# A change to a kernel

A Trainium2 kernel in raw Bass. Each change is traced through the code before it is run; then its result is given, and at the end why.

## The inputs

From the reference program:

~~~python
kernel_name = 'mk_rec_standalone_d1_rec_r8_8636de'
_drawn_inputs = setup_inputs
def setup_inputs(seed: int=0):
    np.random.seed(seed)
    _w = jnp.asarray
    def _rec_inputs():
        import jax
        import jax.numpy as jnp
        _rk = jax.random.key(seed)
        r_bottom_output = -0.000185639 + 0.999941 * jax.random.normal(jax.random.fold_in(_rk, 1), (2048, 27, 128), jnp.float32)
        return r_bottom_output
    r_bottom_output = _rec_inputs()
    def _L0_rec_setup():
        import jax, jax.numpy as jnp
        import numpy as np
        BATCH, NUM_INPUTS, EMB = (4096, 27, 128)
        TOP_SIZES = [1024, 1024, 512, 256, 1]
        INPUT_DIMS = NUM_INPUTS * (NUM_INPUTS - 1) // 2 + EMB + 1
        _TRIL_R, _TRIL_C = np.tril_indices(NUM_INPUTS, k=-1)
        key = jax.random.key(seed)
        ks = jax.random.split(key, 12)
        inp = {'bottom_output': jax.random.normal(ks[0], (BATCH, NUM_INPUTS, EMB), jnp.float32)}
        dims = [INPUT_DIMS] + TOP_SIZES
        for i in range(5):
            fan_in, fan_out = (dims[i], dims[i + 1])
            W = jax.random.normal(ks[1 + 2 * i], (fan_out, fan_in), jnp.float32) * np.sqrt(2.0 / (fan_in + fan_out))
            b = jax.random.normal(ks[2 + 2 * i], (fan_out,), jnp.float32) * np.sqrt(1.0 / fan_out)
            if i == 0:
                W = W.at[:, -1].set(0.0)
            inp[f'W{i}'] = W
            inp[f'b{i}'] = b
        return inp
    _L0_rec_all = _L0_rec_setup()
    _L0_rec_in = {k: v for k, v in _L0_rec_all.items() if k in ('W0', 'b0', 'W1', 'b1', 'W2', 'b2', 'W3', 'b3', 'W4', 'b4')}
    del _L0_rec_all
    return {'r_bottom_output': r_bottom_output, 'L0_rec_W0': _L0_rec_in['W0'], 'L0_rec_b0': _L0_rec_in['b0'], 'L0_rec_W1': _L0_rec_in['W1'], 'L0_rec_b1': _L0_rec_in['b1'], 'L0_rec_W2': _L0_rec_in['W2'], 'L0_rec_b2': _L0_rec_in['b2'], 'L0_rec_W3': _L0_rec_in['W3'], 'L0_rec_b3': _L0_rec_in['b3'], 'L0_rec_W4': _L0_rec_in['W4'], 'L0_rec_b4': _L0_rec_in['b4']}
def setup_inputs(seed=0):
    import zlib
    import numpy as np
    out = dict(_drawn_inputs(seed))
    spreads = {}
    factors = {'L0_rec_b0': 8.0, 'L0_rec_b1': 8.0, 'L0_rec_b2': 4.431}
    for name, (base, spread) in spreads.items():
        noise = np.random.default_rng([zlib.crc32(name.encode()), seed]).standard_normal(out[name].shape)
        drawn = base * np.exp(spread * noise) if base else spread * noise
        out[name] = jnp.asarray(drawn.astype(out[name].dtype))
    for name, factor in factors.items():
        out[name] = (out[name] * factor).astype(out[name].dtype)
    return out
~~~

## The kernel

This version passes the check below. Parts that the changes do not touch are left out, as marked.

~~~python
import numpy as np
import concourse.bass as bass
from concourse import mybir
from contextlib import ExitStack
BATCH, INPUTS, EMB = 2048, 27, 128
SIZES = [1024, 1024, 512, 256]
P = 128
CHUNK = 512
CHUNKS = BATCH // CHUNK
SUB = 128
SUBS = CHUNK // SUB
GROUP = 4
QUAD = P // GROUP
SLICE_GROUPS = 8
HALF_GROUPS = SLICE_GROUPS // 2
SCOLS = SLICE_GROUPS * GROUP * INPUTS
EVEN = INPUTS + INPUTS % 2
GCOLS = GROUP * EVEN
BANK = 512
SLICES_SUB = SUB // (GROUP * SLICE_GROUPS)
SLICES = SUBS * SLICES_SUB
HALVES = 2 * SLICES
APART = (INPUTS - 1) // 2
PAIR_TILES = 3
M_TILE = INPUTS // PAIR_TILES
PAIRS_TILE = M_TILE * APART
KT0 = 1 + PAIR_TILES
ZERO_ROW = PAIRS_TILE
XSLOTS = 4
KT1, KT2, KT3 = SIZES[0] // P, SIZES[1] // P, SIZES[2] // P
MT0, MT1, MT2, MT3 = (s // P for s in SIZES)
TILES = MT0 + MT1 + MT2 + MT3
# ... lines 33 to 39 stand in the diff
    rows[0] = np.arange(EMB)
    for t in range(PAIR_TILES):
        for i in range(PAIRS_TILE):
            m, k = M_TILE * t + i // APART, 1 + i % APART
            flat = (INPUTS + 1) * m + k
            if m == INPUTS - 1:
                r, c = k - 1, k + APART
            else:
                r, c = flat // INPUTS, flat % INPUTS
            hi, lo = max(r, c), min(r, c)
            rows[1 + t, i] = EMB + hi * (hi - 1) // 2 + lo
    rows[KT0 - 1, ZERO_ROW] = EMB + INPUTS * (INPUTS - 1) // 2
    return rows
def rec_program(nc, x_t, x0_t, w0, w1, w2, w3, w4, biases, b4, out):
# ... lines 54 to 57 left out
    with ctx:
        def sb(name, shape, dt=f32):
            return ctx.enter_context(nc.sbuf_tensor(name, shape, dt))
        def sem(name):
            return ctx.enter_context(nc.semaphore(name))
        with nc.sbuf_tensor("w0raw", [P, KT0, SIZES[0]], f32) as w0raw, \
                nc.sbuf_tensor("w2raw", [P, KT2 * SIZES[2]], f32) as w2raw, \
                nc.sbuf_tensor("w3raw", [P, KT3 * SIZES[3]], f32) as w3raw:
            pass
        w0l, w2l = sb("w0l", [P, KT0, SIZES[0]], f32r), sb("w2l", [P, KT2 * SIZES[2]], f32r)
        w3l = sb("w3l", [P, KT3 * SIZES[3]], f32r)
        w0h, w2h = sb("w0h", [P, KT0, SIZES[0]], f32r), sb("w2h", [P, KT2 * SIZES[2]], f32r)
        w3h = sb("w3h", [P, KT3 * SIZES[3]], f32r)
        w1s = sb("w1s", [P, 2, 2, KT1 * P], f32r)
        w1_parts = nc.dram_tensor("w1_parts", [MT1, P, 2, KT1 * P], f32, kind="Internal").ap()
        w4raw = sb("w4raw", [P, MT3, 1])
        w4s = sb("w4s", [P, MT3, 2], f32r)
        stage = sb("stage", [P, 2, LOAD])
        bias = sb("bias", [P, MT0 + MT1 + MT2 + MT3])
        bias4 = sb("bias4", [P, 1])
        ident = sb("ident", [P, P])
        xraw = sb("xraw", [P, XSLOTS, SCOLS])
        with nc.sbuf_tensor("xpad", [P, 2 * XSLOTS, SLICE_GROUPS * GROUP, QUAD], f32) as xpad:
            pass
        xs = sb("xs", [P, XSLOTS, 2, SLICE_GROUPS * GROUP, QUAD], f32r)
        x0raw = sb("x0raw", [P, CHUNK])
        grams2 = sb("grams2", [P, 2, SLICE_GROUPS, 2, INPUTS])
        grams = sb("grams", [P, SUB // GROUP, INPUTS])
        turned = sb("turned", [P, INPUTS, QUAD])
        sums = sb("sums", [P, INPUTS * INPUTS + APART])
        pairs = sb("pairs", [P, PAIR_TILES * PAIRS_TILE])
        featH, featL = sb("featH", [P, KT0, CHUNK], f32r), sb("featL", [P, KT0, CHUNK], f32r)
        h1h, h1l = sb("h1h", [P, MT0, CHUNK], f32r), sb("h1l", [P, MT0, CHUNK], f32r)
        h2h, h2l = sb("h2h", [P, 2, CHUNK], f32r), sb("h2l", [P, 2, CHUNK], f32r)
        act_out = sb("act_out", [P, 2, CHUNK])
        ysum = sb("ysum", [P, SUBS])
        y = sb("y", [P, CHUNKS * SUBS])
        H3 = MT0 - MT2
        work = ctx.enter_context(nc.psum_tensor("work", [P, 2, BANK], f32))
# ... lines 97 to 110 stand in the diff
        xpad_done = sem("xpad_done")
        xh_done, xl_done = sem("xh_done"), sem("xl_done")
        gram_done, grams_out, half_sums = sem("gram_done"), sem("grams_out"), sem("half_sums")
        turned_done, sums_done, pairs_done = sem("turned_done"), sem("sums_done"), sem("pairs_done")
        pairs_t, pairs_hi, pairs_lo = sem("pairs_t"), sem("pairs_hi"), sem("pairs_lo")
        dense_hi, dense_done = sem("dense_hi"), sem("dense_done")
        left_done, left_relu = sem("left_done"), sem("left_relu")
        left_hi, left_split = sem("left_hi"), sem("left_split")
        tile_done, relu_done = sem("tile_done"), sem("relu_done")
        hi_done, split_done = sem("hi_done"), sem("split_done")
        logits_done, ysum_done, y_done, out_done = sem("logits_done"), sem("ysum_done"), sem("y_done"), sem("out_done")
        def ge(eng, s, value):
            if not (isinstance(value, int) and value <= 0):
                eng.wait_ge(s, value)
        def at_first(c):
# ... lines 126 to 136 stand in the diff
            return 16 * (m // 2 + 1)
        def refilled(c, m):
            return 16 * (MT1 // 2 * (c - 1) + m // 2 + 1)
        EARLY = 2
        def nth(c, layer, m, more=True):
            if layer == 0 and m < EARLY:
                return m if at_first(c) else TILES * c + (m - EARLY if m == 0 else m)
            first = {0: 0, 1: MT0, 2: MT0 + MT1, 3: MT0 + MT1 + MT2 + (1 if more else 0)}
            return TILES * c + first[layer] + m
        def slot(layer, m, more=True):
            return nth(0, layer, m, more) % 2 if (layer, m) != (0, 1) else 1
# ... lines 148 to 172 stand in the diff
        LEFT_AFTER = SLICES - LEFT_AT
        def columns(c):
            return RIGHT if at_first(c) else slice(0, CHUNK)
        AHEAD = XSLOTS - 1
        def loads_at(m):
            return range(2 * m + 2 * XSLOTS + 2, min(2 * m + 2 * XSLOTS + 4, SLICES))
        def pair_bank(first):
            return acc[:, 2, :] if first else gps[:, 0, :]
        def first_banks(p):
            return acc[:, 0:2, :] if p % 2 else gps[:, :, :]
# ... lines 183 to 189 stand in the diff
                for step in range(step, step + steps):
                    if step in half_at:
                        on_half(half_at[step])
                    if step in turn_at:
                        on_turn(turn_at[step])
                step += 1
            for m in range(EARLY, MT0):
                passed(KT0)
                on_tile(0, m)
            for m in range(MT1):
                passed(KT1)
                on_tile(1, m)
                if m:
                    passed(MT2)
                after_tile(m)
            passed(MT2)
        @block.sync
        def _(sp):
            def load_x(g, p):
                n = SLICES * g + p
                if isinstance(g, int) and n < SLICES + XSLOTS:
                    ge(sp, xpad_done, n - XSLOTS + 1)
                elif p < XSLOTS:
                    sp.wait_ge(gram_done, 2 * (n - XSLOTS + 1))
                else:
                    sp.wait_ge(xl_done, parts(g, p - XSLOTS))
                sp.dma_start(xraw[:, p % XSLOTS, :], x_t[n, :, :]).then_inc(x_in[p % XSLOTS], 16)
            def load_x0(g):
                ge(sp, dense_done, g)
# ... lines 219 to 257 stand in the diff
                for m in range(MT1):
                    if c == 0:
                        keep_w1(m)
                        if m + 2 < MT1:
                            load_w1(m + 2)
                    elif m + 2 < MT1:
                        refill_w1(c, m + 2)
                    for p in loads_at(m) if more else []:
                        load_x(c + 1, p)
                    if later and m == 0:
                        load_x0(c + 2)
                if later:
                    for p in range(XSLOTS):
                        load_x(c + 2, p)
            for c in range(CHUNKS):
                body(c)
            sp.wait_ge(y_done, CHUNKS)
            sp.dma_start(out, y[:, :]).then_inc(out_done, 16)
            sp.wait_ge(out_done, 16)
        @block.gpsimd
        def _(pool):
            pool.memset(ident[:, :], 0.0).then_inc(ident_zero, 1)
# ... lines 280 to 305 stand in the diff
                n = HALVES * g + h
                act.wait_ge(gram_done, n + 1)
                if h % 2 == 0 and h >= 4:
                    act.wait_ge(half_sums, SLICES * (g - 1) + h // 2 - 1)
                at = h % 2 * HALF_GROUPS
                for q in range(GROUP):
                    rows = slice(q * QUAD, (q + 1) * QUAD)
                    src = gps[rows].rearrange("p b (g w) -> p (b g) w", w=2 * P)[:, :, 0:2 * GCOLS]
                    src = src.rearrange("p g (t c) -> p g t c", c=GCOLS)
                    last = act.activation(grams2[rows, h // 2 % 2, at:at + HALF_GROUPS, :, :],
                                          src[:, :, :, q * EVEN:q * EVEN + INPUTS], ACT.Copy)
                last.then_inc(grams_out, 1)
            def first_from_psum(p):
                act.wait_ge(gram_done, 2 * (p + 1))
                s = p // SLICES_SUB
                if p % SLICES_SUB == 0:
                    ge(act, turned_done, s - 1)
                at = p % SLICES_SUB * SLICE_GROUPS
                for q in range(GROUP):
                    rows = slice(q * QUAD, (q + 1) * QUAD)
                    src = first_banks(p)[rows, :, 0:HALF_GROUPS * GROUP * INPUTS]
                    src = src.rearrange("p b (g c) -> p b g c", c=GROUP * INPUTS)
                    dst = first_grams(s)[rows, at:at + SLICE_GROUPS, :].rearrange("p (b g) n -> p b g n", b=2)
                    last = act.activation(dst, src[:, :, :, q * INPUTS:(q + 1) * INPUTS], ACT.Copy)
                last.then_inc(grams_out, 2)
            def pairs_hi_part(g, s, first=False):
                act.wait_ge(pairs_t, SUBS * g + s + 1)
                dst = featH[0:PAIRS_TILE, 1:KT0, s * SUB:(s + 1) * SUB]
                src = pair_bank(first)[0:PAIRS_TILE, 0:PAIR_TILES * SUB].rearrange("p (t b) -> p t b", b=SUB)
                act.activation(dst, src, ACT.Copy).then_inc(pairs_hi, 1)
            def relu(c, layer, m, bank, more=True):
                n, row = nth(c, layer, m, more), [0, MT0, MT0 + MT1, MT0 + MT1 + MT2][layer] + m
                act.wait_ge(tile_done, n + 1)
                ge(act, split_done, n - 1)
                cols = columns(c) if layer == 0 else slice(0, CHUNK)
                act.activation(act_out[:, slot(layer, m, more), cols], bank[:, cols], ACT.Relu,
                               bias=bias[:, row:row + 1]).then_inc(relu_done, 1)
            def relu_left(m):
                act.wait_ge(left_done, m + 1)
                ge(act, left_split, m - 1)
                act.activation(act_out[:, m % 2, LEFT], work[:, m % 2, LEFT], ACT.Relu, bias=bias[:, m:m + 1])\
                   .then_inc(left_relu, 1)
# ... lines 348 to 384 stand in the diff
                        grams_from_psum(c + 1, h)
                def on_turn(s):
                    if more:
# ... lines 388 to 399 stand in the diff
                    relu(c + 1, 0, 0, work[:, 0, :])
                for m in range(MT3):
                    relu(c, 3, m, acc[:, m, :], more)
                if more:
# ... lines 404 to 409 stand in the diff
        def _(dve):
            for i in range(XSLOTS):
                dve.memset(xpad[:, 2 * i:2 * i + 2, :, INPUTS:], 0.0).then_inc(xpads_zero, 1)
            def input_parts(g, p):
                n = SLICES * g + p
                hi, lo = xs[:, p % XSLOTS, 0, :, 0:INPUTS], xs[:, p % XSLOTS, 1, :, 0:INPUTS]
                dve.wait_ge(x_in[p % XSLOTS], 16 * (SLICES // XSLOTS * g + p // XSLOTS + 1))
                ge(dve, gram_done, 2 * (n - XSLOTS + 1))
                dve.tensor_copy(hi, by_sample(xraw, p)).then_inc(xh_done, 1)
                dve.wait_ge(xh_done, parts(g, p))
                dve.tensor_tensor(lo, by_sample(xraw, p), hi.bitcast(f32), ALU.subtract).then_inc(xl_done, 1)
            def dense_parts(g):
# ... lines 422 to 424 left out
                dve.tensor_tensor(featL[:, 0, :], x0raw[:, :], featH[:, 0, :].bitcast(f32), ALU.subtract)\
                   .then_inc(dense_done, 1)
            def half_sum(g, p):
                n = SLICES * g + p
                dve.wait_ge(grams_out, 2 * (n + 1))
                ge(dve, turned_done, SUBS * g + p // SLICES_SUB)
                at = p % SLICES_SUB * SLICE_GROUPS
# ... lines 432 to 434 left out
            def choose_pairs(n):
# ... lines 436 to 438 left out
                once = bass.AP(v.tensor, v.offset, [v.ap[0], (INPUTS + 1, INPUTS), (1, APART)])
                dve.tensor_copy(pairs[:, :].rearrange("p (m k) -> p m k", k=APART), once).then_inc(pairs_done, 1)
            def first_pairs(s):
                dve.wait_ge(grams_out, 2 * SLICES_SUB * (s + 1))
# ... lines 443 to 446 left out
                dve.tensor_copy(sums[:, 0:INPUTS * INPUTS].rearrange("p (i j) -> p i j", j=INPUTS),
                                turned[:, :, 0:INPUTS]).then_inc(sums_done, 1)
                v = turned[:, 0, 0:APART]
                above = bass.AP(v.tensor, v.offset + APART + 1, [v.ap[0], (QUAD + 1, APART)])
                dve.tensor_copy(sums[:, INPUTS * INPUTS:], above).then_inc(sums_done, 1)
                choose_pairs(s)
            def pair_products(g, s):
                n = SUBS * g + s
                dve.wait_ge(half_sums, SLICES_SUB * (n + 1 - SUBS))
# ... lines 456 to 465 left out
                dve.tensor_tensor(sums[:, INPUTS * INPUTS:], above, below, ALU.add).then_inc(sums_done, 1)
                choose_pairs(n)
            def half_point(g, h):
                p = h // 2
                if h % 2 == 0:
                    if p + AHEAD < SLICES:
                        input_parts(g, p + AHEAD)
                else:
                    half_sum(g, p)
                    if p % SLICES_SUB == SLICES_SUB - 1:
                        pair_products(g, p // SLICES_SUB)
            def pairs_lo_part(g, s, first=False):
                dve.wait_ge(pairs_hi, SUBS * g + s + 1)
                at = slice(s * SUB, (s + 1) * SUB)
                src = pair_bank(first)[0:PAIRS_TILE, 0:PAIR_TILES * SUB].rearrange("p (t b) -> p t b", b=SUB)
                dve.tensor_tensor(featL[0:PAIRS_TILE, 1:KT0, at], src, featH[0:PAIRS_TILE, 1:KT0, at].bitcast(f32),
                                  ALU.subtract).then_inc(pairs_lo, 1)
            def split(c, layer, m, hi, lo, more=True):
                n, cols = nth(c, layer, m, more), columns(c) if layer == 0 else slice(0, CHUNK)
                full, hi, lo = act_out[:, slot(layer, m, more), cols], hi[:, cols], lo[:, cols]
                dve.wait_ge(relu_done, n + 1)
                dve.tensor_copy(hi, full).then_inc(hi_done, 1)
                dve.wait_ge(hi_done, n + 1)
                dve.tensor_tensor(lo, full, hi.bitcast(f32), ALU.subtract).then_inc(split_done, 1)
            def answers(c):
                dve.wait_ge(logits_done, c + 1)
                dve.tensor_reduce(ysum[:, :], acc[:, 3, 0:2 * SUBS].rearrange("p (s t) -> p s t", t=2),
                                  mybir.AxisListType.X, ALU.add).then_inc(ysum_done, 1)
                dve.wait_ge(ysum_done, c + 1)
                dve.tensor_scalar(y[:, c * SUBS:(c + 1) * SUBS], ysum[:, :], bias4[:, 0:1], None, ALU.add)\
                   .then_inc(y_done, 1)
            def split_left(m):
                full, hi, lo = act_out[:, m % 2, LEFT], h1h[:, m, LEFT], h1l[:, m, LEFT]
                dve.wait_ge(left_relu, m + 1)
# ... lines 500 to 505 stand in the diff
                dve.tensor_copy(xpad[:, p % (2 * XSLOTS), :, 0:INPUTS], by_sample(xraw, p)).then_inc(xpad_done, 1)
            dve.memset(featH[:, KT0 - 1, :].bitcast(f32), 0.0).then_inc(zero_done, 1)
            dve.memset(featL[:, KT0 - 1, :].bitcast(f32), 0.0).then_inc(zero_done, 1)
            dve.wait_ge(zero_done, 2)
# ... lines 510 to 518 stand in the diff
                if p > LEFT_AT:
                    split_left(p - LEFT_AT - 1)
                if p + PAD_AHEAD < SLICES:
# ... lines 522 to 537 stand in the diff
                        half_point(c + 1, h)
                def on_turn(s):
                    if more:
                        pairs_lo_part(c + 1, s)
                def on_tile(layer, m):
                    if layer == 0:
# ... lines 544 to 555 stand in the diff
                    split(c + 1, 0, 0, h1h[:, 0, :], h1l[:, 0, :])
                later = c + 2 < CHUNKS
                if later:
                    input_parts(c + 2, 0)
                for m in range(MT3):
                    split(c, 3, m, h2h[:, m, :], h2l[:, m, :], more)
                if later:
                    input_parts(c + 2, 1)
                if more:
                    split(c + 1, 0, 1, h1h[:, 1, :], h1l[:, 1, :])
                if later:
                    input_parts(c + 2, 2)
                if not more:
                    answers(c)
            for m in range(EARLY):
                split(0, 0, m, h1h[:, m, :], h1l[:, m, :])
            for c in range(CHUNKS):
                body(c, c + 1 < CHUNKS)
        @block.tensor
        def _(pe):
# ... lines 576 to 579 left out
            def first_gram(p):
                pe.wait_ge(xpad_done, p + 1)
                ge(pe, grams_out, 2 * (p - 1))
                for k in range(SLICE_GROUPS):
                    four = xpad[:, p % (2 * XSLOTS), k * GROUP:(k + 1) * GROUP, :]
                    at = k % HALF_GROUPS * GROUP * INPUTS
                    last = pe.matmul(first_banks(p)[:, k // HALF_GROUPS, at:at + GROUP * INPUTS],
                                     four.rearrange("p b n -> p (b n)"), four[:, :, 0:INPUTS], start=True, stop=True)
                last.then_inc(gram_done, 2)
            def gram_half(g, h, turned_before):
                n, p = HALVES * g + h, h // 2
                pe.wait_ge(xl_done, parts(g, p))
                pe.wait_ge(grams_out, n)
                pe.wait_ge(pairs_lo, SUBS * g + turned_before)
                for j in range(HALF_GROUPS):
                    k = h % 2 * HALF_GROUPS + j
                    four = slice(k * GROUP, (k + 1) * GROUP)
                    last = pe.matmul(gps[:, j // 2, j % 2 * 2 * P:j % 2 * 2 * P + 2 * GCOLS],
                                     xs[:, p % XSLOTS, 0, four, :].rearrange("p b n -> p (b n)"),
                                     xs[:, p % XSLOTS, :, four, 0:EVEN], start=True, stop=True)
                last.then_inc(gram_done, 1)
            def transpose_pairs(g, s, halves_before, first=False):
                pe.wait_ge(pairs_done, SUBS * g + s + 1)
                if first:
                    ge(pe, pairs_lo, s)
                else:
                    pe.wait_ge(grams_out, HALVES * g + halves_before)
                for t in range(PAIR_TILES):
                    last = pe.transpose(pair_bank(first)[0:PAIRS_TILE, t * SUB:(t + 1) * SUB],
                                        pairs[:, t * PAIRS_TILE:(t + 1) * PAIRS_TILE], ident[:, :])
                last.then_inc(pairs_t, 1)
            def layer0_products(m, samples, after_step=lambda: None):
                cols = slice(m * P, (m + 1) * P)
                for k in range(KT0):
                    rows = slice(0, P if k == 0 else PAIRS_TILE if k < KT0 - 1 else ZERO_ROW + 1)
                    last = product(work[:, m % 2, samples], w0h[rows, k, cols], w0l[rows, k, cols],
# ... lines 616 to 618 left out
                return last
            def layer0_left(m):
                if m == 0:
                    pe.wait_ge(w0_done, W0_LOADS)
                    pe.wait_ge(dense_done, 1)
                    pe.wait_ge(pairs_lo, SUBS // 2)
                ge(pe, left_relu, m - 1)
                layer0_products(m, LEFT).then_inc(left_done, 1)
            def layer0(c, m, after_step=lambda: None):
                if m == 0:
                    pe.wait_ge(dense_done, c + 1)
                    pe.wait_ge(pairs_lo, SUBS * (c + 1))
                if at_first(c) and m < EARLY:
                    pe.wait_ge(left_relu, MT0 - 1 + m)
                if m >= EARLY:
                    pe.wait_ge(relu_done, nth(c, 0, m) - 1)
                layer0_products(m, columns(c), after_step).then_inc(tile_done, 1)
# ... lines 636 to 642 stand in the diff
                if m == 0 and at_first(c):
                    pe.wait_ge(left_split, k + 1)
                if m == 0:
                    pe.wait_ge(split_done, nth(c, 0, max(k, EARLY)) + (k >= EARLY))
                cols = slice(k * P, (k + 1) * P)
                last = product(work[:, m % 2, :], w1s[:, m % 2, 0, cols], w1s[:, m % 2, 1, cols],
                               h1h[:, k, :], h1l[:, k, :], k == 0, k == KT1 - 1)
                if k == KT1 - 1:
# ... lines 651 to 656 stand in the diff
                                   k == 0, k == KT2 - 1)
                    if k == KT2 - 1:
                        last.then_inc(tile_done, 1)
                    after_step()
            def layer3(c, m):
                for k in range(KT3):
                    if m == 0:
                        pe.wait_ge(split_done, nth(c, 2, k) + 1)
                    cols = slice(k * SIZES[3] + m * P, k * SIZES[3] + (m + 1) * P)
                    last = product(acc[:, m, :], w3h[:, cols], w3l[:, cols], h1h[:, H3 + k, :], h1l[:, H3 + k, :],
                                   k == 0, k == KT3 - 1)
                last.then_inc(tile_done, 1)
            def layer4(c, more):
                pe.wait_ge(w4_done, 1)
                pe.wait_ge(split_done, nth(c, 3, MT3 - 1, more) + 1)
                for s in range(SUBS):
                    for k in range(MT3):
                        at = slice(s * SUB, (s + 1) * SUB)
                        dst = acc[:, 3, 2 * s:2 * s + 2]
                        pe.matmul(dst, h2h[:, k, at], w4s[:, k, :], start=k == 0, stop=False)
# ... lines 677 to 682 stand in the diff
                    transpose_pairs(0, (p - TRANSPOSE_AT) // SLICES_SUB, 0, True)
                if p >= LEFT_AT:
                    layer0_left(p - LEFT_AT)
            for m in range(LEFT_AFTER, MT0 - 1):
                layer0_left(m)
            transpose_pairs(0, SUBS - 1, 0, True)
            layer0_left(MT0 - 1)
# ... lines 690 to 702 stand in the diff
                for m in range(EARLY, MT0):
                    layer0(c, m, after_step)
                    after_step()
                    if c and m == EARLY:
                        layer4(c - 1, True)
                for m in range(MT1):
                    for k in range(KT1):
# ... lines 710 to 722 stand in the diff
                    layer0(c + 1, 1)
                else:
                    layer4(c, False)
            for c in range(CHUNKS):
                body(c, c + 1 < CHUNKS)
def kernel(**inputs):
# ... lines 729 to 731 left out
    W = [np.ascontiguousarray(inputs[f"L0_rec_W{i}"]) for i in range(5)]
    b = [np.ascontiguousarray(inputs[f"L0_rec_b{i}"]) for i in range(5)]
    xs = x.reshape(GROUP, QUAD, CHUNKS * SUBS, INPUTS, EMB)
    x_t = xs.transpose(2, 1, 0, 3, 4).reshape(CHUNKS * SLICES, SLICE_GROUPS * GROUP * INPUTS, EMB).transpose(0, 2, 1)
    x0_t = x[:, 0, :].reshape(P, CHUNKS, SUBS, EMB).transpose(1, 3, 2, 0).reshape(CHUNKS, EMB, CHUNK)
# ... lines 737 to 739 left out
    w1 = W[1].reshape(MT1, P, KT1, P).transpose(0, 3, 2, 1).reshape(MT1, P, KT1 * P)
    w2 = W[2].T.reshape(KT2, P, SIZES[2]).transpose(1, 0, 2).reshape(P, W2_LOADS, LOAD).transpose(1, 0, 2)
    w3 = W[3].T.reshape(KT3, P, SIZES[3]).transpose(1, 0, 2).reshape(P, KT3 * SIZES[3])
    w4 = W[4].reshape(MT3, P, 1).transpose(1, 0, 2)
    biases = np.concatenate([v.reshape(-1, P) for v in b[:4]]).T
# ... lines 745 to 749 left out
    args = [given("x_t", x_t), given("x0_t", x0_t), given("w0_t", w0), given("w1_t", w1), given("w2_t", w2),
            given("w3_t", w3), given("w4_t", w4), given("biases", biases), given("b4", b[4].reshape(1, 1))]
# ... lines 752 to 755 left out
~~~

## The check

Each version is built for the chip and then run in the instruction-level simulator with its race detector on. The run must end, and the outputs must be finite and agree with the reference within bounds. A version can fail by a data race, a semaphore race, a deadlock, NaN or inf, wrong values, a read of memory that it has not written, or a refusal by the build. The simulator fills memory that was never written with NaN and refuses most reads of bytes that still belong to an earlier tile.

## Change 1, to the kernel above

~~~diff
--- before.py
+++ after.py
@@ -33,7 +33,6 @@
 LOAD = 1024
 W0_LOADS = KT0
 W2_LOADS = KT2 * SIZES[2] // LOAD
-REST = W2_LOADS + 1
 assert SIZES[0] == KT1 * P == KT3 * SIZES[3] == LOAD and MT1 % 2 == 0 and SLICES % XSLOTS == 0
 def pair_features():
     rows = np.full((KT0, P), -1)
@@ -97,14 +96,17 @@
         acc = ctx.enter_context(nc.psum_tensor("acc", [P, 4, BANK], f32))
         gps = ctx.enter_context(nc.psum_tensor("gps", [P, 2, BANK], f32))
         small_in = sem("small_in")
-        w0_in, w23_in = [sem(f"w0_in{n}") for n in range(W0_LOADS)], [sem(f"w23_in{n}") for n in range(REST)]
+        w0_in = [sem(f"w0_in{n}") for n in range(W0_LOADS)]
+        w2_in, w3_in = [sem(f"w2_in{n}") for n in range(W2_LOADS)], sem("w3_in")
         w_in = [sem(f"w_in{i}") for i in range(2)]
         x_in = [sem(f"x_in{i}") for i in range(XSLOTS)]
         x0_in = sem("x0_in")
         ident_zero, ident_done, zero_done = sem("ident_zero"), sem("ident_done"), sem("zero_done")
         xpads_zero, pads_done = sem("xpads_zero"), sem("pads_done")
         w0_hi, w0_done = sem("w0_hi"), sem("w0_done")
-        w_hi, w_done = sem("w_hi"), sem("w_done")
+        w1_hi, w1_done = sem("w1_hi"), sem("w1_done")
+        w2_hi, w2_done = sem("w2_hi"), sem("w2_done")
+        w3_hi, w3_done = sem("w3_hi"), sem("w3_done")
         w1_kept = [sem(f"w1_kept{i}") for i in range(2)]
         w1_in = [sem(f"w1_in{i}") for i in range(2)]
         w4_hi, w4_done = sem("w4_hi"), sem("w4_done")
@@ -126,11 +128,8 @@
             return isinstance(c, int) and c == 0
         def by_sample(buf, p):
             return buf[:, p % XSLOTS, :].rearrange("p (b n) -> p b n", n=INPUTS)
-        def w23(n):
-            if n == W2_LOADS:
-                return w3raw[:, :], w3h[:, :], w3l[:, :]
-            cols = slice(n * LOAD, (n + 1) * LOAD)
-            return w2raw[:, cols], w2h[:, cols], w2l[:, cols]
+        def w2_part(buf, n):
+            return buf[:, n * LOAD:(n + 1) * LOAD]
         def parts(g, p):
             return SLICES * (g - 1) + p + 1
         def kept(m):
@@ -148,25 +147,30 @@
         L0_STEPS = KT0 * (MT0 - EARLY)
         L1_STEPS = KT1 * MT1
         STEPS = L0_STEPS + L1_STEPS + MT2 * KT2
-        APART_STEPS, TURN_STEPS = 3, 6
         TURN_BEHIND = 10
-        half_at, turn_at, step = {}, {}, 1
-        for h in range(HALVES):
-            half_at[step] = h
-            sub, behind = divmod(h - TURN_BEHIND, 2 * SLICES_SUB)
-            if behind == 0 and sub >= 0:
-                turn_at[step + APART_STEPS] = sub
-                step += TURN_STEPS
-            else:
-                step += APART_STEPS
-        turn_at[STEPS - 6] = SUBS - 1
-        assert sorted(turn_at.values()) == list(range(SUBS)) and max(half_at) + 10 <= STEPS - 6
-        def before(step):
+        def plan(starts, gap, last):
+            half_at, turn_at, step = {}, {}, None
+            for h in range(HALVES):
+                step = starts[h] if h < len(starts) else step + 3
+                sub, behind = divmod(h - 1 - TURN_BEHIND, 2 * SLICES_SUB)
+                if behind == 0 and sub >= 0:
+                    turn_at[step] = sub
+                    step += gap
+                half_at[step] = h
+            turn_at[last] = SUBS - 1
+            assert sorted(turn_at.values()) == list(range(SUBS)) and max(half_at) < last < STEPS
+            return half_at, turn_at
+        plans = [plan([6, 11, 16, 21, 26], 2, STEPS - 1)] + [plan([1], 3, STEPS - 6)] * (CHUNKS - 2) + [({}, {})]
+        def before(c, step):
+            half_at, turn_at = plans[c]
             return (sum(x < step for x in half_at), sum(x < step for x in turn_at))
         LEFT, RIGHT = slice(0, CHUNK // 2), slice(CHUNK // 2, CHUNK)
-        W0_AFTER = [1, 3, 5, 7]
-        W23_AFTER = [11, 12, 13, 14, 15]
-        HI_BEHIND = 2
+        SMALL_AFTER = 3
+        W0_AFTER = [4, 6, 7, 9]
+        W0_HI_AFTER = [3, 5, 7, 9]
+        W0_LO_AT = [5, 6, 9, 10]
+        W4_AT = 10
+        WARM = 13
         PAD_AHEAD = 2
         TRANSPOSE_AT = SLICES_SUB + 2
         LEFT_AT = 2 * SLICES_SUB + 4
@@ -183,7 +187,8 @@
         def first_grams(s):
             return grams2[:, :, :, :, :].rearrange("p a g t n -> p (a g t) n") if s % 2 else grams[:, :, :]
         block = ctx.enter_context(nc.Block())
-        def interleave(on_half, on_turn, on_tile, after_tile):
+        def interleave(c, on_half, on_turn, on_tile, after_tile):
+            half_at, turn_at = plans[c]
             step = 0
             def passed(steps):
                 nonlocal step
@@ -219,39 +224,40 @@
                 sp.dma_start(x0raw[:, :], x0_t[g, :, :]).then_inc(x0_in, 16)
             def load_w1(m):
                 if m >= 2:
-                    sp.wait_ge(w_done, REST + m - 1)
+                    sp.wait_ge(w1_done, m - 1)
                 sp.dma_start(stage[:, m % 2, :], w1[m, :, :]).then_inc(w_in[m % 2], 16)
             def keep_w1(m):
-                sp.wait_ge(w_done, REST + m + 1)
+                sp.wait_ge(w1_done, m + 1)
                 sp.dma_start(w1_parts[m, :, :, :], w1s[:, m % 2, :, :].bitcast(f32)).then_inc(w1_kept[m % 2], 16)
             def refill_w1(c, m):
                 sp.wait_ge(w1_kept[m % 2], kept(m))
                 sp.wait_ge(tile_done, nth(c, 1, m - 2) + 1 if m >= 2 else nth(c - 1, 1, MT1 - 2 + m) + 1)
                 sp.dma_start(w1s[:, m % 2, :, :].bitcast(f32), w1_parts[m, :, :, :]).then_inc(w1_in[m % 2], 16)
-            load_x(0, 0)
-            sp.dma_start(w4raw[:, :, :], w4).then_inc(small_in, 16)
-            sp.dma_start(bias[:, :], biases).then_inc(small_in, 16)
-            sp.dma_start(bias4[:, :], b4.to_broadcast([P, 1])).then_inc(small_in, 16)
-            for p in range(1, SLICES):
+            for p in range(SLICES):
                 load_x(0, p)
+                if p == SMALL_AFTER:
+                    sp.dma_start(bias[:, :], biases).then_inc(small_in, 16)
+                    sp.dma_start(w4raw[:, :, :], w4).then_inc(small_in, 16)
+                    sp.dma_start(bias4[:, :], b4.to_broadcast([P, 1])).then_inc(small_in, 16)
                 if p in W0_AFTER:
                     n = W0_AFTER.index(p)
                     sp.dma_start(w0raw[:, n, :], w0[n, :, :]).then_inc(w0_in[n], 16)
-                if p == W0_AFTER[-1] + 1:
+                if p == W0_AFTER[-1] - 1:
                     load_x0(0)
-                if p in W23_AFTER:
-                    n = W23_AFTER.index(p)
-                    sp.dma_start(w23(n)[0], w2[n, :, :] if n < W2_LOADS else w3).then_inc(w23_in[n], 16)
+            for p in range(2):
+                load_x(1, p)
+            for m in range(2):
+                load_w1(m)
+            for p in range(2, XSLOTS):
+                load_x(1, p)
+            for n in range(W2_LOADS):
+                sp.dma_start(w2_part(w2raw, n), w2[n, :, :]).then_inc(w2_in[n], 16)
+            sp.dma_start(w3raw[:, :], w3).then_inc(w3_in, 16)
             load_x0(1)
-            for p in range(XSLOTS):
-                load_x(1, p)
             def body(c):
                 more, later = c + 1 < CHUNKS, c + 2 < CHUNKS
-                for m in range(2):
-                    if c == 0:
-                        load_w1(m)
-                    else:
-                        refill_w1(c, m)
+                for m in range(2 if c else 0):
+                    refill_w1(c, m)
                 if more:
                     for p in range(XSLOTS, 2 * XSLOTS + 2):
                         load_x(c + 1, p)
@@ -280,26 +286,6 @@
             pool.wait_ge(ident_zero, 1)
             pool.affine_select(out=ident[:, :], in_=ident[:, :], compare_op=ALU.not_equal, fill=1.0, base=0,
                                pattern=[[-1, P]], channel_multiplier=1).then_inc(ident_done, 1)
-            def w1_lo(m):
-                pool.wait_ge(w_hi, REST + m + 1)
-                pool.tensor_tensor(w1s[:, m % 2, 1, :], stage[:, m % 2, :], w1s[:, m % 2, 0, :].bitcast(f32),
-                                   ALU.subtract).then_inc(w_done, 1)
-            for n in range(W0_LOADS):
-                pool.wait_ge(w0_hi, n + 1)
-                pool.tensor_tensor(w0l[:, n, :], w0raw[:, n, :], w0h[:, n, :].bitcast(f32), ALU.subtract)\
-                    .then_inc(w0_done, 1)
-            def w23_lo(n):
-                raw, hi, lo = w23(n)
-                pool.wait_ge(w_hi, n + 1)
-                pool.tensor_tensor(lo, raw, hi.bitcast(f32), ALU.subtract).then_inc(w_done, 1)
-            for n in range(REST - 1):
-                w23_lo(n)
-            pool.wait_ge(gram_done, 2 * SLICES)
-            for i in range(XSLOTS):
-                pool.memset(xs[:, i, :, :, INPUTS:].bitcast(f32), 0.0).then_inc(pads_done, 1)
-            w23_lo(REST - 1)
-            for m in range(MT1):
-                w1_lo(m)
         @block.scalar
         def _(act):
             def grams_from_psum(g, h):
@@ -348,37 +334,38 @@
             def w0_hi_part(n):
                 act.wait_ge(w0_in[n], 16)
                 act.activation(w0h[:, n, :], w0raw[:, n, :], ACT.Copy).then_inc(w0_hi, 1)
-            def w23_hi(n):
-                act.wait_ge(w23_in[n], 16)
-                raw, hi, _ = w23(n)
-                act.activation(hi, raw, ACT.Copy).then_inc(w_hi, 1)
-            def w1_hi(m):
+            def w2_hi_part(n):
+                act.wait_ge(w2_in[n], 16)
+                act.activation(w2_part(w2h, n), w2_part(w2raw, n), ACT.Copy).then_inc(w2_hi, 1)
+            def w3_hi_part():
+                act.wait_ge(w3_in, 16)
+                act.activation(w3h[:, :], w3raw[:, :], ACT.Copy).then_inc(w3_hi, 1)
+            def w1_hi_part(m):
                 act.wait_ge(w_in[m % 2], kept(m))
                 if m >= 2:
                     act.wait_ge(tile_done, nth(0, 1, m - 2) + 1)
                     act.wait_ge(w1_kept[m % 2], kept(m - 2))
-                else:
-                    act.wait_ge(tile_done, nth(0, 0, EARLY) + 1)
-                act.activation(w1s[:, m % 2, 0, :], stage[:, m % 2, :], ACT.Copy).then_inc(w_hi, 1)
-            act.wait_ge(small_in, 48)
-            act.activation(w4s[:, :, 0:1], w4raw[:, :, :], ACT.Copy).then_inc(w4_hi, 1)
+                act.activation(w1s[:, m % 2, 0, :], stage[:, m % 2, :], ACT.Copy).then_inc(w1_hi, 1)
             act.wait_ge(zero_done, 2)
             for p in range(SLICES):
                 first_from_psum(p)
                 if p >= TRANSPOSE_AT and (p - TRANSPOSE_AT) % SLICES_SUB == 0:
                     pairs_hi_part(0, (p - TRANSPOSE_AT) // SLICES_SUB, True)
-                if p - HI_BEHIND in W0_AFTER:
-                    w0_hi_part(W0_AFTER.index(p - HI_BEHIND))
+                if p in W0_HI_AFTER:
+                    w0_hi_part(W0_HI_AFTER.index(p))
+                if p == W4_AT:
+                    act.wait_ge(small_in, 48)
+                    act.activation(w4s[:, :, 0:1], w4raw[:, :, :], ACT.Copy).then_inc(w4_hi, 1)
                 if p >= LEFT_AT:
                     relu_left(p - LEFT_AT)
-                if p - HI_BEHIND in W23_AFTER:
-                    w23_hi(W23_AFTER.index(p - HI_BEHIND))
-            w23_hi(REST - 2)
+                if p == SLICES - 2:
+                    w1_hi_part(0)
             for m in range(LEFT_AFTER, MT0 - 1):
                 relu_left(m)
+                if m == LEFT_AFTER:
+                    w1_hi_part(1)
             pairs_hi_part(0, SUBS - 1, True)
             relu_left(MT0 - 1)
-            w23_hi(REST - 1)
             def body(c, more):
                 def on_half(h):
                     if more:
@@ -388,12 +375,16 @@
                         pairs_hi_part(c + 1, s)
                 def on_tile(layer, m):
                     relu(c, layer, m, work[:, m % 2, :])
-                    if c == 0 and layer == 0 and m < EARLY + 2:
-                        w1_hi(m - EARLY)
+                    if c == 0 and layer == 0 and m == EARLY:
+                        w2_hi_part(2)
+                    if c == 0 and layer == 0 and m == EARLY + 1:
+                        w2_hi_part(3)
                 def after_tile(m):
                     if c == 0 and m + 2 < MT1:
-                        w1_hi(m + 2)
-                interleave(on_half, on_turn, on_tile, after_tile)
+                        w1_hi_part(m + 2)
+                    if c == 0 and m == 1:
+                        w3_hi_part()
+                interleave(c, on_half, on_turn, on_tile, after_tile)
                 for m in range(MT2):
                     relu(c, 2, m, acc[:, m, :])
                 if more:
@@ -404,6 +395,7 @@
                     relu(c + 1, 0, 1, work[:, 1, :])
             for m in range(EARLY):
                 relu(0, 0, m, work[:, m, :])
+                w2_hi_part(m)
             for c in range(CHUNKS):
                 body(c, c + 1 < CHUNKS)
         @block.vector
@@ -500,6 +492,24 @@
                 dve.tensor_copy(hi, full).then_inc(left_hi, 1)
                 dve.wait_ge(left_hi, m + 1)
                 dve.tensor_tensor(lo, full, hi.bitcast(f32), ALU.subtract).then_inc(left_split, 1)
+            def w0_lo_part(n):
+                dve.wait_ge(w0_hi, n + 1)
+                dve.tensor_tensor(w0l[:, n, :], w0raw[:, n, :], w0h[:, n, :].bitcast(f32), ALU.subtract)\
+                   .then_inc(w0_done, 1)
+            def w1_lo_part(m):
+                dve.wait_ge(w1_hi, m + 1)
+                dve.tensor_tensor(w1s[:, m % 2, 1, :], stage[:, m % 2, :], w1s[:, m % 2, 0, :].bitcast(f32),
+                                  ALU.subtract).then_inc(w1_done, 1)
+            def w2_lo_part(n):
+                dve.wait_ge(w2_hi, n + 1)
+                dve.tensor_tensor(w2_part(w2l, n), w2_part(w2raw, n), w2_part(w2h, n).bitcast(f32), ALU.subtract)\
+                   .then_inc(w2_done, 1)
+            def w3_lo_part():
+                dve.wait_ge(w3_hi, 1)
+                dve.tensor_tensor(w3l[:, :], w3raw[:, :], w3h[:, :].bitcast(f32), ALU.subtract).then_inc(w3_done, 1)
+            def zero_pads(i):
+                dve.wait_ge(gram_done, 2 * (SLICES - 2 * (XSLOTS - 1 - i)))
+                dve.memset(xs[:, i, :, :, INPUTS:].bitcast(f32), 0.0).then_inc(pads_done, 1)
             def pad_input(p):
                 dve.wait_ge(x_in[p % XSLOTS], 16 * (p // XSLOTS + 1))
                 ge(dve, gram_done, 2 * (p - 2 * XSLOTS + 1))
@@ -510,9 +520,6 @@
             dve.wait_ge(xpads_zero, XSLOTS)
             for p in range(PAD_AHEAD):
                 pad_input(p)
-            dve.wait_ge(w4_hi, 1)
-            dve.tensor_tensor(w4s[:, :, 1:2], w4raw[:, :, :], w4s[:, :, 0:1].bitcast(f32), ALU.subtract)\
-               .then_inc(w4_done, 1)
             for p in range(SLICES):
                 if p > TRANSPOSE_AT and (p - TRANSPOSE_AT) % SLICES_SUB == 1:
                     pairs_lo_part(0, (p - TRANSPOSE_AT) // SLICES_SUB, True)
@@ -522,16 +529,26 @@
                     pad_input(p + PAD_AHEAD)
                 if p >= SLICES_SUB and p % SLICES_SUB == 0:
                     first_pairs(p // SLICES_SUB - 1)
-                if p == LEFT_AT - 2:
+                if p in W0_LO_AT:
+                    w0_lo_part(W0_LO_AT.index(p))
+                if p == LEFT_AT - 1:
                     dense_parts(0)
+                    dve.wait_ge(w4_hi, 1)
+                    dve.tensor_tensor(w4s[:, :, 1:2], w4raw[:, :, :], w4s[:, :, 0:1].bitcast(f32), ALU.subtract)\
+                       .then_inc(w4_done, 1)
+                if LEFT_AT < p < SLICES - 1:
+                    zero_pads(p - LEFT_AT - 1)
+                    input_parts(1, p - LEFT_AT - 1)
+            w1_lo_part(0)
             first_pairs(SUBS - 1)
             for m in range(LEFT_AFTER - 1, MT0 - 2):
                 split_left(m)
             pairs_lo_part(0, SUBS - 1, True)
             for m in range(MT0 - 2, MT0):
                 split_left(m)
-            for p in range(AHEAD):
-                input_parts(1, p)
+            for i in range(2, XSLOTS):
+                zero_pads(i)
+            input_parts(1, 2)
             def body(c, more):
                 def on_half(h):
                     if more:
@@ -544,12 +561,20 @@
                         split(c, 0, m, h1h[:, m, :], h1l[:, m, :])
                         if c and m == EARLY + 1:
                             answers(c - 1)
+                        if c == 0 and m == EARLY:
+                            w1_lo_part(1)
                     else:
                         split(c, 1, m, h2h[:, m % 2, :], h2l[:, m % 2, :])
                 def after_tile(m):
                     if more and m == 0:
                         dense_parts(c + 1)
-                interleave(on_half, on_turn, on_tile, after_tile)
+                    if c == 0 and m + 2 < MT1:
+                        w1_lo_part(m + 2)
+                    if c == 0 and m % 2 == 0:
+                        w2_lo_part(m // 2)
+                    if c == 0 and m == MT1 - 1:
+                        w3_lo_part()
+                interleave(c, on_half, on_turn, on_tile, after_tile)
                 for m in range(MT2):
                     split(c, 2, m, h1h[:, H3 + m, :], h1l[:, H3 + m, :])
                 if more:
@@ -636,7 +661,7 @@
             def layer1(c, m, k):
                 if k == 0:
                     if at_first(c):
-                        pe.wait_ge(w_done, REST + m + 1)
+                        pe.wait_ge(w1_done, m + 1)
                     else:
                         pe.wait_ge(w1_in[m % 2], refilled(c, m))
                     pe.wait_ge(relu_done, nth(c, 1, m) - 1)
@@ -651,6 +676,8 @@
                     last.then_inc(tile_done, 1)
             def layer2(c, k, after_step):
                 pe.wait_ge(split_done, nth(c, 1, k) + 1)
+                if c == 0 and k % 2 == 0:
+                    pe.wait_ge(w2_done, k // 2 + 1)
                 for m in range(MT2):
                     cols = slice(k * SIZES[2] + m * P, k * SIZES[2] + (m + 1) * P)
                     last = product(acc[:, m, :], w2h[:, cols], w2l[:, cols], h2h[:, k % 2, :], h2l[:, k % 2, :],
@@ -677,6 +704,8 @@
                         last = pe.matmul(dst, h2l[:, k, at], w4s[:, k, :], start=False, stop=k == MT3 - 1)
                 last.then_inc(logits_done, 1)
             pe.wait_ge(ident_done, 1)
+            for _ in range(WARM):
+                pe.transpose(acc[:, 3, 0:P], ident[:, :], ident[:, :])
             for p in range(SLICES):
                 first_gram(p)
                 if p >= TRANSPOSE_AT and (p - TRANSPOSE_AT) % SLICES_SUB == 0:
@@ -690,13 +719,14 @@
             for m in range(EARLY):
                 layer0(0, m)
             def body(c, more):
+                half_at, turn_at = plans[c]
                 step = 0
                 def after_step():
                     nonlocal step
                     if more and step in half_at:
-                        gram_half(c + 1, half_at[step], before(step)[1])
+                        gram_half(c + 1, half_at[step], before(c, step)[1])
                     if more and step in turn_at:
-                        transpose_pairs(c + 1, turn_at[step], before(step)[0])
+                        transpose_pairs(c + 1, turn_at[step], before(c, step)[0])
                     step += 1
                 if c == 0:
                     pe.wait_ge(pads_done, XSLOTS)
@@ -710,13 +740,12 @@
                         layer1(c, m, k)
                         after_step()
                     if m:
-                        if m == 1:
-                            pe.wait_ge(w_done, W2_LOADS)
                         layer2(c, m - 1, after_step)
                 layer2(c, KT2 - 1, after_step)
                 if more:
                     layer0(c + 1, 0)
-                pe.wait_ge(w_done, REST)
+                if c == 0:
+                    pe.wait_ge(w3_done, 1)
                 for m in range(MT3):
                     layer3(c, m)
                 if more:
~~~

### Trace

1. Hunks in order.
- `w23_in`, `w_hi`, `w_done` split into `w2_in[n]`, `w3_in` and `w1/w2/w3_hi`, `w1/w2/w3_done`.
- `plans[c]`: per-chunk steps for gram halves and turns.
- SP: small loads move behind slice 3; `W0_AFTER=[4,6,7,9]`; w1, w2, w3 loads follow chunk 0.
- GpSimd keeps only `ident`.
- ACT: w0, w4, w1, w2, w3 hi parts moved; the `small_in` wait moves to p=10; `w1_hi_part` loses its wait on `tile_done` for m<2.
- DVE: lo parts, `zero_pads(i)`, `input_parts(1,0..1)` inside the first loop.
- PE: 13 warm transposes into `acc[:,3]`; new `w1_done`, `w2_done`, `w3_done` waits.

Constants: SLICES_SUB=4, SLICES=16, HALVES=32, XSLOTS=4, TRANSPOSE_AT=6, LEFT_AT=12, LEFT_AFTER=4, W2_LOADS=4, TILES=22, STEPS=24+64+32=120.

2. Aliases. `w0raw`, `w2raw`, `w3raw` are freed, and `w0l`, `w2l`, `w3l` of equal sizes follow in the same order, so each lo part overwrites its raw in place. `xpad` [P,8,32,32] is freed and `xs` [P,4,2,32,32] takes its bytes, so `xs[:, i]` covers xpad slots 2i and 2i+1. `w1s` and `stage` come after `w3h` and overlap no raw tensor. The dropped `tile_done` wait for m<2 guarded no earlier user of `w1s`; `w_in[m%2] >= kept(m) = 16` orders the `stage` read.

3. `zero_pads(i)` waits `gram_done >= 2*(16-2*(3-i))`: 20, 24, 28, 32. Slots 2i, 2i+1 are last read by `first_gram(8+2i)` and `first_gram(9+2i)`, complete at 2*(10+2i) = 20, 24, 28, 32, an exact match. `LEFT_AT < p < 15` gives p=13, 14, so i=0, 1; i=2, 3 follow the loop. The memset hits columns 27 onward, last written by the opening memsets, which `xpads_zero >= 4` closes.

`input_parts(1,0)` waits `gram_done >= 2*(16-4+1) = 26`, past the 20 needed. `input_parts(1,1)` waits 28 against 24, and `input_parts(1,2)` 30 against 28. Slot 3 is written in `half_point(1,0)` with 32. `pads_done >= 4` stands before PE's body 0.

4. Can the first loop deadlock? `input_parts(1,0)` at p=13 needs `first_gram(12)` and `load_x(1,0)`.
- `load_x(1,0)`, n=16, waits `xpad_done >= 13`; `load_x(0,15)` waits 12. `pad_input(p+2)` precedes these lines, so `pad_input(15)` is issued by p=13.
- `first_gram(12)` needs `grams_out >= 22`, from `first_from_psum(10)`. PE passes `transpose_pairs(0,1)` at p=10, needing `first_pairs(1)` at DVE p=8.
- At p=14, `first_gram(13)` follows `layer0_left(0)`: `w0_done >= 4` (DVE p=10), `dense_done` (p=11), `pairs_lo >= 2` (p=11). All are earlier.
- `w0_lo_part(0)` at DVE p=5 needs ACT p=3 and the load after `load_x(0,4)` (`xpad_done >= 1`). Part 1 at p=6: ACT p=5, `first_gram(5)`, `xpad_done >= 6`, issued at p=3. Part 3 at p=10: ACT p=9, load after `load_x(0,9)`. `w4_hi` at ACT p=10 is consumed at DVE p=11.
- `w1_lo_part(0)` needs ACT p=14: `first_gram(14)`, `transpose_pairs(0,2)` (DVE p=12), `relu_left(2)` with `left_split >= 1` (p=13). The w1 load follows `load_x(1,1)`, `xpad_done >= 14`. PE reaches all of these without `first_pairs(3)`.

No cycle forms.

5. `small_in >= 48` is the full count of three DMAs and now stands at ACT p=10. `bias` is first read in `relu_left(0)` at p=12, after it. `w4raw` on DVE is behind `w4_hi`. `bias4` in `answers` is behind `logits_done`, and DVE itself passed `w4_hi` earlier, so the DMA is ordered.

6. Plans. Plan 0: starts 6, 11, 16, 21, 26, then +3; h=10 at 44. At h=11 the turn is at 47 and the half at 49. h=18 is at 70, turn 73, h=19 at 75. h=26 is at 96, turn 99, h=27 at 101, h=31 at 113, last turn 119 < 120. The middle plan gives h=10 at 31, turn 34, half 37, the same as the old schedule; h=31 at 103 < 114. All three engines use `plans[c]` through the same step numbering. The turn at step 119 falls in the final `passed(MT2)`: `pairs_lo_part(1,3)` needs only `transpose_pairs`, which waits `pairs_done >= 8` from `half_point(1,31)` at step 113 and `grams_out >= 64`. `layer0(1,0)` waits `pairs_lo >= 8` afterwards. `gps` stays guarded by `grams_out` and `pairs_lo` from `before(c, step)`.

7. The w1 chain in body 0.
- `w1_hi_part(1)` stands after `relu_left(4)`; `w1_lo_part(1)` after tile (0,2).
- `w1_hi_part(m+2)` in `after_tile(m)` waits `w_in >= kept(m+2)`, `tile_done` of layer 1 tile m and `w1_kept >= kept(m)`. SP runs `keep_w1(m)` on `w1_done >= m+1`, then `load_w1(m+2)` on the same count, so the `stage` overwrite follows the lo read.
- Could SP be stuck earlier? Before `keep_w1(0)` it issues `load_x(1,4..9)`; p=9 waits `xl_done >= 6`, `input_parts(1,5)` at h=4, step 26. `after_tile(0)` stands at step 39 (30 after layer 0, 8 steps, 1 for the tile), later. `loads_at(0)` needs `input_parts(1,7)` at h=8, step 38, before 39. `loads_at(1)` needs h=12 at step 52; `after_tile(1)` comes after steps 48–51, and its `w1_hi_part(3)` needs only `keep_w1(1)` and `load_w1(3)`, issued before `loads_at(1)`. `after_tile(2)` at step 65 needs h=12 done, and it is. `loads_at(2)` needs h=16 at step 64, before `after_tile(3)` at 78.
- `w1_done` now comes from one engine in order 0..7, so each count names one part.

8. w2 and w3. `W2_LOADS=4` parts of 1024 columns each hold two k of 512. `w2_lo_part(m//2)` sits in `after_tile(0,2,4,6)`. `layer2(0,k)` runs after layer 1 tile k+1 and waits `w2_done >= k//2+1`, issued in `after_tile(k)`, which depends on nothing PE issues later. Odd k inherits the wait. `w2_hi_part(0..3)` run after the first four relus. `w3_lo_part` at `after_tile(7)` precedes steps 116–119 and the `w3_done` wait before `layer3`. The raw-to-lo overwrite waits on the hi semaphore each time. `load_x0(1)` waits `dense_done >= 1`, met at DVE p=11.

9. Operand legality on DVE. The new `tensor_tensor` ops write f32r SBUF from two SBUF inputs, both starting at partition 0; the Trainium skill's VectorE page names the hang only for inputs in different quadrants. `w0l` overlaps `w0raw` exactly, element for element, not partially. The memset goes through an f32 view of a strided region with a contiguous run of 5.

10. Warm transposes. `acc[:,3,0:128]` is fp32, within one bank, reading `ident` after `ident_done`. Thirteen writes hit the same bytes from one engine; the Trainium skill's PSUM page states that matmuls start and complete in program order. The first loop uses `acc` banks 0–2, `gps` and `work`, so no other engine touches bank 3 then. Its next writer, `layer2` m=3, has `start` at k=0. Its first reader, `relu(0,2,3)`, waits on `tile_done` from a later matmul.

11. Weighing. No wait cycle, uncovered read or ambiguous count was found. The riskiest new access is the early write into `xs` over live `xpad` slots, closed by `gram_done >= 2*(SLICES-2*(XSLOTS-1-i))` and the 26/28/30 waits of `input_parts`. The waits of `dense_parts` and `pair_products` are left out. The forecast is a pass.

Verdict before the run: it passes the check (chance of passing: 72 in 100).

### Result

The version passed the check. It also gave the right result on a Trainium2 chip.

## Why change 1 passed

A near version read memory that it had not written, or went out of bounds:

~~~text
RuntimeError: Attempt to read data for sbuf tensor xs (id: 24) accessed memory that's potentially conflicting with
  - xpad (line 79, 
~~~

From that version to this one:

~~~diff
--- before.py
+++ after.py
@@ -103,5 +103,5 @@
         x0_in = sem("x0_in")
         ident_zero, ident_done, zero_done = sem("ident_zero"), sem("ident_done"), sem("zero_done")
-        xpads_zero = sem("xpads_zero")
+        xpads_zero, pads_done = sem("xpads_zero"), sem("pads_done")
         w0_hi, w0_done = sem("w0_hi"), sem("w0_done")
         w1_hi, w1_done = sem("w1_hi"), sem("w1_done")
@@ -508,4 +508,7 @@
                 dve.wait_ge(w3_hi, 1)
                 dve.tensor_tensor(w3l[:, :], w3raw[:, :], w3h[:, :].bitcast(f32), ALU.subtract).then_inc(w3_done, 1)
+            def zero_pads(i):
+                dve.wait_ge(gram_done, 2 * (SLICES - 2 * (XSLOTS - 1 - i)))
+                dve.memset(xs[:, i, :, :, INPUTS:].bitcast(f32), 0.0).then_inc(pads_done, 1)
             def pad_input(p):
                 dve.wait_ge(x_in[p % XSLOTS], 16 * (p // XSLOTS + 1))
@@ -535,4 +538,5 @@
                        .then_inc(w4_done, 1)
                 if LEFT_AT < p < SLICES - 1:
+                    zero_pads(p - LEFT_AT - 1)
                     input_parts(1, p - LEFT_AT - 1)
             w1_lo_part(0)
@@ -543,4 +547,6 @@
             for m in range(MT0 - 2, MT0):
                 split_left(m)
+            for i in range(2, XSLOTS):
+                zero_pads(i)
             input_parts(1, 2)
             def body(c, more):
@@ -723,4 +729,6 @@
                         transpose_pairs(c + 1, turn_at[step], before(c, step)[0])
                     step += 1
+                if c == 0:
+                    pe.wait_ge(pads_done, XSLOTS)
                 for m in range(EARLY, MT0):
                     layer0(c, m, after_step)
~~~

`xpad` is freed and `xs` takes the same bytes: both are 8·32·32 fp32 per partition, and `xs[:, i]` covers xpad slots 2i and 2i+1. `input_parts` writes only columns `0:INPUTS` of `xs`, while `gram_half` reads the stationary operand over all 32 columns (`"p b n -> p (b n)"`) and the moving one over `0:EVEN`, 28 columns. Columns 27 to 31 therefore need a writer under the name `xs`.

The change deletes the GpSimd memsets that did this and puts `zero_pads(i)` on DVE. Its wait, `gram_done >= 2 * (SLICES - 2 * (XSLOTS - 1 - i))` = 20, 24, 28, 32, is the completion count of `first_gram(9)`, (11), (13), (15), the last readers of those slots. PE then waits `pads_done >= XSLOTS` before body 0, ahead of the first `gram_half` at step 6.

The near version lacks `zero_pads` and that wait. Its pad columns were last written by the opening memset under `xpad`, and the message reports a read of `xs` conflicting with `xpad`, likely the first `gram_half` matmul. The rule is the checker's, from the message: most reads of bytes that still belong to an earlier tensor are refused. By the code those bytes already held 0.0; no run of the near version on a chip is shown.

The trace in hindsight. Step 3 decided it: the 20/24/28/32 match and `pads_done >= 4`. It treated `zero_pads` only as an overwrite hazard and never noted that `gram_half` reads columns 27 to 31, the role the near version exposes.

Step 4: "`xpad_done >= 6`, issued at p=3" follows from `pad_input(p + 2)` and holds.

Step 7 holds in "`loads_at(0)` needs `input_parts(1,7)` at h=8": `loads_at(0)` is p=10, 11, needing inputs 6 and 7 (h=6, h=8), so the bound stands; "`loads_at(1)` needs h=12 at step 52": inputs 8, 9 at h=10, 12, which also stands. Step 7 is false in its positions for `after_tile`. `passed(steps)` advances `step` by exactly `steps`, because the `for` leaves it on the last index and `step += 1` follows. Layer 0 therefore takes 24 steps, not 30, and `after_tile(0..3)` stand at 32, 44 (after steps 40–43), 56 and 68, not at 39, after 48–51, 65 and 78. Step 38 is thus not before `after_tile(0)`, but `w1_hi_part(2)` there needs only `keep_w1(0)` and `load_w1(2)`, issued before `loads_at(0)`. The later bounds are 38 < 44, 52 < 56 and 64 < 68, so no cycle forms and the conclusion stands.

Step 8's `dense_done` and step 4's `dense_parts` rested on left-out waits; the pass settles them.

To carry over. When a block that initialises part of an aliased SBUF tensor moves to another engine, check both that every column a later matmul reads is written under the new tensor's name before that read, and that the write waits for the last reader of the old tensor in those bytes.
